# A change to a kernel

A Trainium2 kernel in raw Bass for eight cores. Each change is traced through the code before it is run; then its result is given, and at the end why.

## The inputs

From the reference program:

~~~python
kernel_name = 'mk_xattn_ffn_d4_seqx_r8_2d1d85'
~~~

The reference program's inputs, by name, type and shape, before any split over the cores:

~~~text
x: float32 [16, 64, 512]
ctx_4096: float32 [16, 64, 512]
mask_BxSxS2_ff0: float32 [16, 64, 64]
mask_1x1xSxS2_ff0: float32 [1, 1, 64, 64]
L0_xattn_Wq_w: float32 [512, 512]
L0_xattn_Wq_b: float32 [512]
L0_xattn_Wk_w: float32 [512, 512]
L0_xattn_Wk_b: float32 [512]
L0_xattn_fn_w: float32 [512]
L0_xattn_qn_w: float32 [512]
L0_xattn_kn_w: float32 [512]
L0_ffn_base_W: float32 [512, 512]
L0_ffn_gate_W: float32 [28, 512]
L0_ffn_lora_A: float32 [28, 8, 512]
L0_ffn_lora_B: float32 [28, 512, 8]
L1_xattn_wq: float32 [512, 4096]
L1_xattn_wk: float32 [512, 1024]
L1_xattn_wv: float32 [512, 1024]
L1_xattn_wo: float32 [4096, 512]
L1_ffn_weight_packed: int32 [8192, 16]
L1_ffn_weight_scale: float16 [8192, 1]
L1_ffn_weight_var_mask: bool [8192]
L1_ffn_bias: float32 [512]
L2_xattn_Wq: float32 [4096, 512]
L2_xattn_Wk: float32 [1024, 512]
L2_xattn_Wv: float32 [1024, 512]
L2_xattn_Wo: float32 [512, 4096]
L2_xattn_q_norm_w: float32 [128]
L2_xattn_k_norm_w: float32 [128]
L2_ffn_router_w: float32 [4, 512]
L2_ffn_A: float32 [4, 16, 512]
L2_ffn_B: float32 [4, 512, 16]
L3_xattn_Wq: float32 [512, 4096]
L3_xattn_Wk: float32 [512, 512]
L3_xattn_Wv: float32 [512, 512]
L3_xattn_Wo: float32 [4096, 512]
L3_ffn_W_base: float32 [512, 512]
L3_ffn_b_base: float32 [512]
L3_ffn_A_w: float32 [16, 512]
L3_ffn_B_w: float32 [512, 16]
L3_ffn_router_w: float32 [8, 512]
L3_ffn_cores: float32 [8, 16, 16]
~~~

## The kernel

This version passes the check below. Parts that the changes do not touch are left out, as marked.

~~~python
from contextlib import ExitStack
import concourse.bass as bass
import numpy as np
from concourse import mybir
F32 = mybir.dt.float32
F32R = mybir.dt.float32r
F16 = mybir.dt.float16
I32 = mybir.dt.int32
U32 = mybir.dt.uint32
U8 = mybir.dt.uint8
ALU = mybir.AluOpType
ACT = mybir.ActivationFunctionType
AX_X = mybir.AxisListType.X
P = 128
CORES = 8
B, S, D = 16, 64, 512
BPC = B // CORES
KC = D // P
HD = 128
HEADS = 32
GH = 4
GROUPS = HEADS // GH
NEG = -1.0e30
NKV = 8 * HD
C_BLK, C_COS, C_SIN, C_IOTA, C_END = 0, 128, 256, 384, 416
LAYERS = ("L1", "L2", "L3")
LAG_Q, LAG_S, LAG_P, LAG_O = 1, 2, 3, 4
STEPS = GROUPS + LAG_O
class Ffn:
    def __init__(self, name, phase, base, bias, experts, rank, mix, scale):
        self.name, self.phase, self.base, self.bias, self.experts, self.rank = name, phase, base, bias, experts, rank
        self.mix, self.scale = mix, scale
        self.wide = experts * rank
        self.chunks = 2 if self.wide > P else 1
        self.chunk = self.wide // self.chunks if self.chunks > 1 else P
        self.down = (rank if mix else self.wide) + experts
# ... lines 37 to 40 left out
FFNS = {f.name: f for f in (F0, F1, F2, F3)}
def layer_blocks(lay):
    out = []
    for i in range(STEPS):
        if i < GROUPS:
            out.append((lay, "q", i))
        if lay == "L3" and i == 0:
            out += [("L3", "k", "x"), ("L3", "v", "x")]
        if 0 <= i - LAG_O:
            out.append((lay, "o", i - LAG_O))
    return out
STREAM = [("L0", "q"), ("L0", "k"), ("L1", "k", 0), ("L1", "k", 1), ("L1", "v", 0), ("L1", "v", 1)]
# ... lines 53 to 55 left out
def weight_of(block):
    return block[:2] if block[0] == "L3" and block[1] != "q" and block[1] != "o" else block
WEIGHTS = list(dict.fromkeys(weight_of(b_) for b_ in STREAM if b_[0] != "F1"))
F1_BLOCK = STREAM.index(("F1", "base"))
RAW, SPLIT = 5, 4
AHEAD = 3
BLOCK = KC * D
DENSE = [b_ for b_ in STREAM if b_[1] in ("k", "q", "v")]
GATES = ["F0", "F2", "F3"]
for f_, before_ in (("F0", ("L2", "v", 0)), ("F2", ("L3", "k", "ctx")), ("F3", ("L3", "q", GROUPS - 1))):
    DENSE.insert(DENSE.index(before_) + 1, (f_, "gate"))
SPLIT_PHASES = [0, 1, 2, 3, 4, 6, 7]
GATE_PHASES = [FFNS[f_].phase for f_ in GATES]
TURNS = [("x", 0), ("L0", "q"), ("L0", "k"), ("L1", "k", 0), ("L1", "k", 1), ("x", 1), ("x", 2)]
# ... lines 70 to 72 left out
NORMED = [d_ for d_ in DENSE if d_[0] == "L2" and d_[1] in "kq"]
ROWS = [t_ for t_ in TURNS if t_[0] in ("L0", "L1", "L2", "L3")]
ROTATED = [t_ for t_ in ROWS if t_[0] == "L1"]
POOL_ADDS = [("L1", "k", 1)] + [("L1", "q", g_) for g_ in range(LAG_O, GROUPS)]
GROUP_USES = {lay_: [(lay_, g_) for g_ in range(GROUPS)] for lay_ in LAYERS}
SCORES = ["L0"] + GROUP_USES["L1"] + GROUP_USES["L2"] + GROUP_USES["L3"] + ["F3"]
PTURNS = ["L0", "F0"] + GROUP_USES["L1"] + GROUP_USES["L2"] + ["F2"] + GROUP_USES["L3"] + ["F3"]
TRANSPOSED = GROUP_USES["L1"] + GROUP_USES["L2"]
OUTS = GROUP_USES["L1"] + GROUP_USES["L2"] + GROUP_USES["L3"]
SUMS = ["L0", "F0", "L1", "F1", "L2", "F2", "L3", "F3"]
def build(nc, a, out):
    with ExitStack() as ctx:
        def sb(name, cols, dt=F32):
            return ctx.enter_context(nc.sbuf_tensor(name, [P, cols], dt))
        def sem(name):
            return ctx.enter_context(nc.semaphore(name))
        bank = [ctx.enter_context(nc.psum_tensor(f"bank{i}", [P, 512], F32)) for i in range(8)]
        dense_bank, turn_bank, score_bank, pt_bank, o_bank, sum_bank = bank[0:2], bank[2], bank[3], bank[4], bank[5:7], bank[7]
        x = sb("x", D)
        xn = sb("xn", D)
        xT, cT = [[sb(f"{n}_{p}", KC * P, F32R)[:, :].rearrange("p (c r) -> p c r", c=KC) for p in ("hi", "lo")] for n in ("xT", "cT")]
        raw = [sb(f"w_raw{i}", BLOCK) for i in range(RAW)]
        split = [[sb(f"w_{p}{i}", BLOCK, F32R) for p in ("hi", "lo")] for i in range(SPLIT)]
        l0_rows = sb("l0_rows", 2 * D)
        c_nat, feat = l0_rows[:, 0:D], l0_rows[:, D:2 * D]
        x32 = c_nat
        gate_w = sb("gate_w", KC * F0.down)
        identity, cst = sb("identity", P), sb("cst", C_END)
        bq_row, bk_row, fn_row = sb("bq_row", D), sb("bk_row", D), sb("fn_row", D)
        m1, m2 = sb("m1", 4 * S), sb("m2", 4 * S)
        up = {"F0": sb("up_F0", 2 * D), "F2": sb("up_F2", D), "F3": sb("up_F3", D)}
        cores = sb("cores", P)
        rows = [sb(f"rows{i}", D) for i in range(2)]
        rope_a, rope_b = sb("rope_a", D), sb("rope_b", D)
        squares = rope_b
        kT = [sb(f"kT{i}", NKV) for i in range(2)]
        v = [sb(f"v{i}", BPC * NKV) for i in range(2)]
        qT = [sb(f"qT{i}", GH * P) for i in range(2)]
        s_sb = sb("s_sb", 512)
        st_sb = sb("st_sb", 2 * P)
        probs = [sb(f"probs{i}", 512) for i in range(2)]
        pT = [sb(f"pT{i}", 512) for i in range(2)]
        oT = [[sb(f"oT_{p}{i}", GH * P, F32R)[:, :].rearrange("p (h r) -> p h r", h=GH) for p in ("hi", "lo")] for i in range(2)]
        hm = sb("hm", 2 * P)
        mT = sb("mT", P)
        packed, scale16, mask_words = sb("packed", 2 * D, I32), sb("scale16", 2 * D, F16), sb("mask_words", D // 2, I32)
        nib, scales = up["F0"][:, :].bitcast(I32), l0_rows[:, :]
        mask8 = mask_words[:, :].bitcast(U8)
        small = sb("small", 192)
        idx8 = sb("idx8", 8, U32)
        ident = identity[:, :]
# ... lines 124 to 150 left out
        o_full, o_hi, o_lo, wo_done = sem("o_full"), sem("o_hi"), sem("o_lo"), sem("wo_done")
# ... lines 152 to 158 left out
        zeroed, norm_ready = sem("zeroed"), sem("norm_ready")
        dve_step = sem("dve_step")
        def nth(uses, use):
            return uses.index(use) + 1
        def slot_loads(n):
            return len([m for m in range(n + 1) if m % RAW == n % RAW and m != F1_BLOCK])
        def at(*block_):
            return STREAM.index(block_)
        def summed(name):
            if name in LAYERS:
                return wo_done, nth(OUTS, (name, GROUPS - 1))
            return sum_full, nth([u for u in SUMS if u not in LAYERS], name)
        def used(n):
            block_ = STREAM[n]
            if block_[1] == "o":
                return wo_done, nth(OUTS, (block_[0], block_[2]))
            if block_[1] == "base":
                return summed(block_[0])
            return dense_full, nth(DENSE, block_)
        HALVES = [slice(0, BLOCK // 2), slice(BLOCK // 2, BLOCK)]
        def chunks(n):
            return [t[:, :].rearrange("p (c n) -> p c n", c=KC) for t in split[n % SPLIT]]
        def heads(ap):
            return ap.rearrange("p (h d) -> p h d", h=GH)
        def turned(ap):
            return ap.rearrange("p (c r) -> p c r", r=P)
        x_banks = (turn_bank, pt_bank)
        def l3_rows(of):
            return [(b if of == "x" else 1 - b, slice(b * S, (b + 1) * S)) for b in range(BPC)]
        START_TURNS = ("ctx", "feat")
        def split_with_q(lay, i):
            if lay != "L2":
                return [at(lay, "q", i) + AHEAD] if i < GROUPS else []
            if i == GROUPS:
                return [at(lay, "o", i - LAG_O) + AHEAD - 1]
            return [at(lay, "q", i) + AHEAD - 1] if 0 < i < GROUPS else []
        def split_with_o(lay, i):
            return [at(lay, "o", i - LAG_O) + AHEAD - (lay == "L2" and i < GROUPS)] if i >= LAG_O else []
        def last_group(lay):
            return lay, GROUPS - 1
        def phase_of(use):
            return SUMS.index(use if use in SUMS else use[0])
        def scored(use):
            return (st_full, nth(TRANSPOSED, use)) if use in TRANSPOSED else (s_full, nth(SCORES, use))
        block = ctx.enter_context(nc.Block())
        @block.sync
        def _(sp):
            sp.dma_start(x[:, :], a["x"]).then_inc(s_x, 16)
            sp.dma_start(c_nat, a["ctx"]).then_inc(s_ctx, 16)
            for n, name in enumerate(STREAM):
                if name == ("L0", "k"):
                    sp.dma_start(fn_row[:, :], a["fn"].partition_broadcast(P)).then_inc(s_fn, 16)
                if name == ("L1", "k", 1):
                    sp.dma_start(bq_row[:, :], a["bq"].partition_broadcast(P)).then_inc(s_row[0], 16)
                if name == ("L1", "v", 0):
                    sp.dma_start(bk_row[:, :], a["bk"].partition_broadcast(P)).then_inc(s_row[1], 16)
                    sp.dma_start(qk_raw, a["qkw"]).then_inc(s_row[1], 16)
                    sp.dma_start(cst[:, :], a["cst"]).then_inc(s_cst, 16)
                if name == ("F0", "base"):
                    sp.dma_start(gate_w[:, :], a["gF0"]).then_inc(s_gate, 16)
                    sp.dma_start(up["F0"][0:F0.chunk, :], a["upF0"]).then_inc(s_up0, 16)
                if name == ("L1", "q", 0):
                    sp.dma_start(m1[:, :], a["m1"]).then_inc(s_mask, 16)
                    sp.dma_start(m2[:, :], a["m2"]).then_inc(s_mask, 16)
                    sp.dma_start(norms, a["norms"]).then_inc(s_mask, 16)
                if name == ("L1", "q", 0):
                    sp.dma_start(packed[:, :], a["packed"]).then_inc(s_f1, 16)
                    sp.dma_start(scale16[:, :], a["scale16"]).then_inc(s_f1, 16)
                    sp.dma_start(mask_words[:, :], a["mask8"]).then_inc(s_f1, 16)
                if name == ("L1", "q", 5):
                    sp.dma_start(up["F2"][:, :], a["upF2"]).then_inc(s_up, 16)
                    sp.dma_start(up["F3"][:, :], a["upF3"]).then_inc(s_up, 16)
                    sp.dma_start(cores[:, :], a["cores"]).then_inc(s_up, 16)
                if name in (("L1", "q", 4), ("L3", "q", 4)):
                    f = F2 if name[0] == "L1" else F3
                    sp.wait_ge(dense_full, nth(DENSE, ((F0 if f is F2 else F2).name, "gate")))
                    sp.dma_start(gate_w[:, 0:KC * f.down], a["g" + f.name]).then_inc(s_gate, 16)
                if name == ("L1", "q", 4):
                    sp.wait_ge(x_added, nth(SUMS, "L0"))
                    sp.dma_start(bq_row[:, :], a["biasF1"].partition_broadcast(P)).then_inc(s_bias[0], 16)
                    sp.dma_start(bk_row[:, :], a["biasF3"].partition_broadcast(P)).then_inc(s_bias[1], 16)
                if n == F1_BLOCK:
                    continue
                if n >= RAW:
                    sp.wait_ge(w_lo, n - RAW + 1)
                sp.dma_start(raw[n % RAW][:, :], a["w"][WEIGHTS.index(weight_of(name))]).then_inc(raw_loaded[n % RAW], 16)
            sp.wait_ge(x_added, nth(SUMS, "F3"))
            sp.dma_start(out, x[:, :]).then_inc(s_out, 16)
            sp.wait_ge(s_out, 16)
        @block.gpsimd
        def _(pool):
            pool.memset(eps5, 1e-5)
            pool.memset(eps6, 1e-6).then_inc(eps_ready, 1)
            pool.memset(hm[:, :], 0.0)
            for area in v:
                ins = pool.memset(area[:, :], 0.0)
            ins.then_inc(zeroed, 1)
            rope_after = {at(*use) + AHEAD: [use] for use in POOL_ADDS if use[1] == "q"}
            rope_after[at("L1", "v", 1)] = [use for use in POOL_ADDS if use[1] == "k"]
            for n, name in enumerate(STREAM):
                for use in rope_after.get(n, []):
                    m = ROWS.index(use)
                    pool.wait_ge(rotated, nth(ROTATED, use))
                    pool.wait_ge(turn_full, nth(TURNS, ROWS[m - 2]))
                    nc.gpsimd.tensor_tensor(rows[m % 2][:, :], rope_a[:, :], rope_b[:, :], ALU.add).then_inc(rows_ready, 1)
                for f, after in ((F1, ("F1", "base")), (F3, ("F3", "base"))):
                    if name == after:
                        pool.wait_ge(xn_ready, f.phase + 1)
                        pool.wait_ge(s_bias[f is F3], 16)
                        row = bk_row if f is F3 else bq_row
                        nc.gpsimd.tensor_tensor(x[:, :], x[:, :], row[:, :], ALU.add).then_inc(bias_added, 1)
        @block.scalar
        def _(act):
            def high_half(n, j):
                if n >= len(STREAM):
                    return
                if n == F1_BLOCK:
                    act.wait_ge(f1_ready, 2 * j + 2)
                elif j == 0:
                    act.wait_ge(raw_loaded[n % RAW], 16 * slot_loads(n))
                if j == 0 and n >= SPLIT:
                    act.wait_ge(*used(n - SPLIT))
                half = HALVES[j]
                nc.scalar.activation(split[n % SPLIT][0][:, half], raw[n % RAW][:, half], ACT.Copy).then_inc(w_hi, 1)
            def high_w(n):
                high_half(n, 0)
                high_half(n, 1)
            steps = [0]
            def chain(ins):
                steps[0] += 1
                ins.then_inc(act_step, 1)
                act.wait_ge(act_step, steps[0])
            def root(dst, src, scale, eps, done):
                chain(nc.scalar.activation(dst, src, ACT.Ln, scale=scale, bias=eps))
                nc.scalar.activation(dst, dst, ACT.Exp, scale=-0.5).then_inc(done, 1)
            def norm_x(phase):
                act.wait_ge(var_x, phase + 1)
                root(rstd, mv[:, 1:2], 1.0, eps5, root_x)
            def norm_heads(use):
                act.wait_ge(var_heads, nth(NORMED, use))
                root(rn, ss, 1.0 / HD, eps5, root_heads)
            def high_turned(use, dst):
                n = START_TURNS.index(use)
                act.wait_ge(start_full, n + 1)
                nc.scalar.activation(dst, turned(o_bank[n][:, :]), ACT.Copy).then_inc(start_hi, 1)
            def by_half(area, j):
                return area[:, j * 2:j * 2 + 2, :]
            def x_turned(phase, j):
                if j == 0:
                    act.wait_ge(x_half, phase + 1)
                else:
                    act.wait_ge(turn_full, nth(TURNS, ("x", phase)))
                return turned(x_banks[j][:, 0:2 * P])
            def high_x(phase):
                for j in range(2):
                    src = x_turned(phase, j)
                    nc.scalar.activation(by_half(xT[0], j), src, ACT.Copy).then_inc(x_hi, 1)
            def plain_x(phase):
                for j in range(2):
                    src = x_turned(phase, j)
                    ins = nc.scalar.activation(by_half(turned(x32), j), src, ACT.Copy)
                    ins.then_inc(turn_free if phase == F2.phase and j else x_plain, 1)
            def copy_turned(use, dst, src, scale=1.0):
                act.wait_ge(turn_full, nth(TURNS, use))
                nc.scalar.activation(dst, src, ACT.Copy, scale=scale).then_inc(turn_free, 1)
            def turned_keys(lay, j):
                use = (lay, "k", j)
                src = heads(turn_bank[:, :])
                if lay != "L3":
                    if lay == "L2":
                        act.wait_ge(norm_ready, 1)
                    copy_turned(use, heads(kT[LAYERS.index(lay)][:, j * D:(j + 1) * D]), src, norm_w if lay == "L2" else 1.0)
                    return
                act.wait_ge(st_full, nth(TRANSPOSED, last_group("L1")))
                act.wait_ge(turn_full, nth(TURNS, use))
                dst = kT[0][:, :].rearrange("p (h b k) -> p h b k", h=4, b=BPC)
                for i, (b, place) in enumerate(l3_rows(j)):
                    ins = nc.scalar.activation(dst[:, :, b, place], src[:, :, i * S:(i + 1) * S], ACT.Copy)
                ins.then_inc(turn_free, 1)
            def values(lay, j):
                use = (lay, "v", j)
                n = DENSE.index(use)
                act.wait_ge(dense_full, n + 1)
                act.wait_ge(zeroed, 1)
                src = dense_bank[n % 2]
                if lay == "L3":
                    act.wait_ge(o_full, nth(OUTS, last_group("L1")))
                    for b, place in l3_rows(j):
                        ins = nc.scalar.activation(v[0][place, b * D:(b + 1) * D], src[place, :], ACT.Copy)
                else:
                    for b in range(BPC):
                        place = slice((1 - b) * S, (2 - b) * S)
                        ins = nc.scalar.activation(v[LAYERS.index(lay)][place, b * NKV + j * D:b * NKV + (j + 1) * D], src[place, :], ACT.Copy)
                ins.then_inc(dense_free[n % 2], 1)
            def square_heads(use):
                n = DENSE.index(use)
                act.wait_ge(dense_full, n + 1)
                act.wait_ge(rows_ready, ROWS.index(use))
                nc.scalar.activation(squares[:, :], dense_bank[n % 2][:, :], ACT.Square).then_inc(squared, 1)
            def exp_scores(use, width, scale, total=None):
                act.wait_ge(s_shift, nth(SCORES, use))
                sv = s_sb[:, 0:width]
                if total is None:
                    nc.scalar.activation(sv, sv, ACT.Exp, scale=scale).then_inc(s_exp, 1)
                else:
                    nc.scalar.activation(sv, sv, ACT.Exp, scale=scale, accum_out=total).then_inc(s_exp, 1)
            def copy_probs(use, width=512, rows_=P, scale=1.0):
                n = PTURNS.index(use)
                act.wait_ge(pt_full, n + 1)
                if n >= 2 and PTURNS[n - 2] in OUTS:
                    act.wait_ge(o_full, nth(OUTS, PTURNS[n - 2]))
                elif n >= 2:
                    act.wait_ge(*summed(PTURNS[n - 2]))
                nc.scalar.activation(pT[n % 2][0:rows_, 0:width], pt_bank[0:rows_, 0:width], ACT.Copy, scale=scale).then_inc(pt_ready, 1)
            def copy_scores_t(use):
                n = TRANSPOSED.index(use)
                act.wait_ge(st_full, n + 1)
                act.wait_ge(s_full, SCORES.index(use))
                nc.scalar.activation(st_sb[:, :], score_bank[:, 2 * P:4 * P], ACT.Copy).then_inc(st_ready, 1)
            def high_o(use):
                n = OUTS.index(use)
                act.wait_ge(o_full, n + 1)
                if n >= 2:
                    act.wait_ge(wo_done, n - 1)
                dst = oT[n % 2][0].rearrange("p h (b r) -> p b h r", b=BPC)
                nc.scalar.activation(dst, o_bank[n % 2][:, :].rearrange("p (b h r) -> p b h r", b=BPC, h=GH), ACT.Copy).then_inc(o_hi, 1)
            nc.scalar.preload_act_table_set("natural_log_exp_and_others")
            act.dma_start(ident, a["ident"]).then_inc(s_ident, 16)
            act.wait_ge(eps_ready, 1)
            norm_x(0)
            act.wait_ge(s_ctx, 16)
            nc.scalar.activation(squares[:, :], c_nat, ACT.Square, accum_out=feat_ss).then_inc(squared, 1)
            act.wait_ge(squared, 1)
            root(feat_r, feat_ss, 1.0 / D, eps6, root_l0)
            high_x(0)
            high_w(at("L0", "q"))
            high_turned("ctx", cT[0])
            high_turned("feat", oT[0][0])
            high_w(at("L0", "k"))
# ... lines 398 to 419 left out
            def ffn(f, between=None):
                act.wait_ge(gate_in, 2 + ("F0", "F2", "F3").index(f.name) + 1)
                if f.mix:
                    nc.scalar.activation(gates[:, 0:f.experts], gates[:, 0:f.experts], ACT.Exp, accum_out=gate_a).then_inc(gate_out, 1)
                else:
                    nc.scalar.activation(gate_e, gate_d, ACT.Exp).then_inc(gate_out, 1)
                if between:
                    between()
                copy_probs(f.name, f.chunks * P, f.chunk, 1.0 if f.mix else f.scale)
                if f.mix:
                    act.wait_ge(s_full, nth(SCORES, f.name))
                    nc.scalar.activation(mT[:, :], score_bank[:, 0:P], ACT.Copy, scale=f.scale).then_inc(mx_ready, 1)
            def copy_queries(use):
                n = OUTS.index(use)
                if n >= 2:
                    act.wait_ge(*scored(OUTS[n - 2]))
                copy_turned((use[0], "q", use[1]), qT[n % 2][:, :].rearrange("p (b h r) -> p h b r", b=BPC, h=GH),
                            turn_bank[:, :].rearrange("p (h b r) -> p h b r", h=GH, b=BPC))
# ... lines 438 to 522 left out
            def between():
                turned_keys("L3", "ctx")
                high_half(at("L3", "k", "x"), 0)
# ... lines 526 to 537 left out
        def _(dve):
            steps = [0]
            def mark(ins):
                steps[0] += 1
                ins.then_inc(dve_step, 1)
                return steps[0]
            def chain(ins):
                dve.wait_ge(dve_step, mark(ins))
            def low_w(n):
                if n >= len(STREAM):
                    return
                dve.wait_ge(w_hi, 2 * n + 2)
                hi, lo = split[n % SPLIT]
                nc.vector.tensor_tensor(lo[:, :], raw[n % RAW][:, :], hi[:, :].bitcast(F32), ALU.subtract).then_inc(w_lo, 1)
            def low_turned(use, hi, lo):
                n = START_TURNS.index(use)
                dve.wait_ge(start_hi, n + 1)
                nc.vector.tensor_tensor(lo, turned(o_bank[n][:, :]), hi.bitcast(F32), ALU.subtract).then_inc(start_lo, 1)
            def low_x(phase):
                for j in range(2):
                    dve.wait_ge(x_hi, 2 * SPLIT_PHASES.index(phase) + j + 1)
                    of = lambda area: area[:, 2 * j:2 * j + 2, :]
                    nc.vector.tensor_tensor(of(xT[1]), turned(x_banks[j][:, 0:2 * P]), of(xT[0]).bitcast(F32), ALU.subtract)\
                        .then_inc(turn_free if j else x_lo, 1)
            def layer_norm(phase, between=None):
                chain(nc.vector.bn_stats(stats, x[:, :]))
                nc.vector.bn_aggr(mv, stats).then_inc(var_x, 1)
                if between:
                    between()
                dve.wait_ge(root_x, phase + 1)
                if phase >= 1:
                    dve.wait_ge(turn_full, nth(TURNS, ("x", phase - 1)))
                nc.vector.tensor_scalar(xn[:, :], x[:, :], mv[:, 0:1], rstd, ALU.subtract, ALU.mult).then_inc(xn_ready, 1)
            def add_sum(name, biases=0):
                if biases:
                    dve.wait_ge(bias_added, biases)
                dve.wait_ge(*summed(name))
                nc.vector.tensor_tensor(x[:, :], sum_bank[:, :], x[:, :], ALU.add).then_inc(x_added, 1)
                dve.wait_ge(x_added, nth(SUMS, name))
            def rows_of(use):
                n = ROWS.index(use)
                if n >= 1:
                    dve.wait_ge(rows_ready, n)
                if n >= 2:
                    dve.wait_ge(turn_full, nth(TURNS, ROWS[n - 2]))
                return rows[n % 2][:, :]
            def rope(use):
# ... lines 585 to 594 left out
                nc.vector.tensor_tensor(tb[:, :, 0:h2], src[:, :, h2:HD], table(C_SIN, h2), ALU.mult)
                nc.vector.tensor_tensor(tb[:, :, h2:HD], src[:, :, 0:h2], table(C_SIN + h2, h2), ALU.mult).then_inc(rotated, 1)
                dve.wait_ge(rotated, nth(ROTATED, use))
                dve.sem_inc(dense_free[n % 2], 1)
                if use not in POOL_ADDS:
                    nc.vector.tensor_tensor(dst, rope_a[:, :], rope_b[:, :], ALU.add).then_inc(rows_ready, 1)
            def norm_heads(use):
                n = DENSE.index(use)
                dst = rows_of(use)
                dve.wait_ge(squared, 3 + nth(NORMED, use))
                nc.vector.tensor_reduce(ss, heads(squares[:, :]), AX_X, ALU.add).then_inc(var_heads, 1)
                dve.wait_ge(root_heads, nth(NORMED, use))
                nc.vector.tensor_tensor(heads(dst), heads(dense_bank[n % 2][:, :]), rn.unsqueeze(2).to_broadcast([P, GH, HD]), ALU.mult)\
                    .then_inc(rows_ready, 1)
                dve.wait_ge(rows_ready, nth(ROWS, use))
                dve.sem_inc(dense_free[n % 2], 1)
            def copy_rows(use):
                n = DENSE.index(use)
                dst = rows_of(use)
                dve.wait_ge(dense_full, n + 1)
                nc.vector.tensor_copy(dst, dense_bank[n % 2][:, :]).then_inc(rows_ready, 1)
                dve.wait_ge(rows_ready, nth(ROWS, use))
                dve.sem_inc(dense_free[n % 2], 1)
            def take_rows(use):
                {"L1": rope, "L2": norm_heads, "L3": copy_rows}[use[0]](use)
            def gates_top2(f, bank_):
# ... lines 621 to 627 left out
                chain(nc.vector.max(top8, logits))
                nc.vector.tensor_tensor(gate_d, top8[:, 1:2], top8[:, 0:1], ALU.subtract).then_inc(gate_in, 1)
                chain(nc.vector.max_index(idx8[:, :], top8, logits))
                chain(nc.vector.tensor_copy(idxf, idx8[:, 0:2]))
# ... lines 632 to 640 left out
            def gates_all(f, bank_):
                e, r = f.experts, f.rank
                chain(nc.vector.tensor_reduce(gate_d, bank_[:, r:r + e], AX_X, ALU.max))
                nc.vector.tensor_scalar(gates[:, 0:e], bank_[:, r:r + e], gate_d, None, ALU.subtract).then_inc(gate_in, 1)
                dve.wait_ge(gate_out, 3)
                chain(nc.vector.reciprocal(gate_r, gate_a))
                return bank_[:, 0:r].unsqueeze(1).to_broadcast([P, e, r])
            def middle(f):
                n = DENSE.index((f.name, "gate"))
                dve.wait_ge(dense_full, n + 1)
                dve.wait_ge(zeroed, 1)
                h = (gates_all if f.mix else gates_top2)(f, dense_bank[n % 2])
                e = f.experts
                nc.vector.scalar_tensor_tensor(out=hm[:, 0:f.wide].rearrange("p (e r) -> p e r", e=e), in0=h, scalar=gate_r,
                                               in1=gates[:, 0:e].unsqueeze(2).to_broadcast([P, e, f.rank]),
                                               op0=ALU.mult, op1=ALU.mult).then_inc(p_ready, 1)
                dve.wait_ge(p_ready, nth(PTURNS, f.name))
                dve.sem_inc(dense_free[n % 2], 1)
            def f1_nibbles(part):
                if part:
                    chain(nc.vector.tensor_scalar(packed[:, :], packed[:, :], 15, None, ALU.bitwise_and))
                else:
                    chain(nc.vector.tensor_scalar(nib, packed[:, :], 4, 15, ALU.logical_shift_right, ALU.bitwise_and))
            def f1_scales(part):
                if part:
                    chain(nc.vector.tensor_tensor(scales, scale16[:, :], scales, ALU.mult))
                else:
                    dve.wait_ge(s_f1, 3 * 16)
                    chain(nc.vector.tensor_scalar(scales, mask8, 0.5, 0.5, ALU.mult, ALU.add))
            def f1_weight(half):
                dve.wait_ge(w_lo, F1_BLOCK - RAW + 1)
                dst = raw[F1_BLOCK % RAW][:, HALVES[half]].rearrange("p (s n) -> p s n", s=2)
                of_half = slice(half * D, (half + 1) * D)
                for part, src in enumerate((packed[:, :], nib)):
                    nc.vector.scalar_tensor_tensor(out=dst[:, part, :], in0=src[:, of_half], scalar=-8.0, in1=scales[:, of_half],
                                                   op0=ALU.add, op1=ALU.mult).then_inc(f1_ready, 1)
# ... lines 677 to 687 left out
            def l0_rows_of(j):
                return rows[ROWS.index(("L0", j)) % 2][:, :]
            def add_bias(j, row):
                n = DENSE.index(("L0", j))
                dve.wait_ge(dense_full, n + 1)
                nc.vector.tensor_tensor(l0_rows_of(j), dense_bank[n % 2][:, :], row[:, :], ALU.add).then_inc(gate_in, 1)
                dve.wait_ge(gate_in, n + 1)
                dve.sem_inc(dense_free[n % 2], 1)
            def scale_rows(j):
                dve.wait_ge(root_l0, 2 + ("q", "k").index(j))
                nc.vector.tensor_scalar(l0_rows_of(j), l0_rows_of(j), r0[j], None, ALU.mult).then_inc(rows_ready, 1)
# ... lines 699 to 720 left out
            chain(nc.vector.tensor_reduce(mx[:, 0:1], sv, AX_X, ALU.max))
            nc.vector.tensor_scalar(sv, sv, mx[:, 0:1], None, ALU.subtract).then_inc(s_shift, 1)
            dve.wait_ge(s_exp, 1)
            chain(nc.vector.reciprocal(rc[:, 0:1], sm[:, 0:1]))
# ... lines 725 to 729 left out
            def attend(lay):
# ... lines 731 to 733 left out
                def shift_scores(use):
                    dve.wait_ge(p_ready, PTURNS.index(use))
                    dve.wait_ge(s_full, nth(SCORES, use))
                    src = score_bank[:, 0:4 * w].rearrange("p (j k) -> p j k", j=4)
                    if not wide:
                        m = m1 if lay == "L1" else m2
                        nc.vector.scalar_tensor_tensor(out=s_sb[:, 0:4 * w], in0=score_bank[:, 0:4 * w], scalar=float(HD) ** -0.5, in1=m[:, :],
                                                       op0=ALU.mult, op1=ALU.add).then_inc(s_free, 1)
                        dve.wait_ge(s_free, nth(SCORES, use))
                        src = sv
                    chain(nc.vector.tensor_reduce(mx, src, AX_X, ALU.max))
                    nc.vector.tensor_tensor(sv, src, mx.unsqueeze(2).to_broadcast([P, 4, w]), ALU.subtract).then_inc(s_shift, 1)
                def low_o(use):
                    n = OUTS.index(use)
                    dve.wait_ge(o_hi, n + 1)
                    hi, lo = [o.rearrange("p h (b r) -> p b h r", b=BPC) for o in oT[n % 2]]
                    nc.vector.tensor_tensor(lo, o_bank[n % 2][:, :].rearrange("p (b h r) -> p b h r", b=BPC, h=GH), hi.bitcast(F32),
                                            ALU.subtract).then_inc(o_lo, 1)
                def probabilities(use):
                    dve.wait_ge(s_exp, nth(SCORES, use))
                    chain(nc.vector.tensor_reduce(sm, sv, AX_X, ALU.add))
                    chain(nc.vector.reciprocal(rc, sm))
                    n = OUTS.index(use)
                    if n >= 2:
                        dve.wait_ge(pt_full, nth(PTURNS, OUTS[n - 2]))
                    dst = probs[n % 2][:, 0:4 * w].rearrange("p (j k) -> p j k", j=4)
                    nc.vector.tensor_tensor(dst, sv, rc.unsqueeze(2).to_broadcast([P, 4, w]), ALU.mult).then_inc(p_ready, 1)
                for i in range(STEPS):
                    if 0 <= i - LAG_O and i < GROUPS:
# ... lines 763 to 843 left out
        def _(pe):
            def stream(dst, n, lhs, first, last, high=None, low=None, between={}):
                whi, wlo = chunks(n)
                def high_low():
                    for c in range(KC):
                        if c == 0:
                            pe.wait_ge(w_lo, n + 1)
                        yield nc.tensor.matmul(dst, lhs(c)[0], wlo[:, c, :], start=False, stop=last and not low and c == KC - 1)
                def low_high():
                    for c in range(KC):
                        if low:
                            low(c)
                        yield nc.tensor.matmul(dst, lhs(c)[1], whi[:, c, :], start=False, stop=last and bool(low) and c == KC - 1)
# ... lines 857 to 862 left out
                def both():
                    yield from high_low() if low else low_high()
                    yield from low_high() if low else high_low()
# ... lines 866 to 869 left out
            def high_of(phase):
                def wait(c):
                    if c % 2 == 0:
                        pe.wait_ge(x_hi, 2 * SPLIT_PHASES.index(phase) + c // 2 + 1)
                return wait
            def low_of(phase):
                def wait(c):
                    if c == 0:
                        pe.wait_ge(x_lo, SPLIT_PHASES.index(phase) + 1)
                    elif c == 2:
                        pe.wait_ge(turn_free, nth(TURNS, ("x", phase)))
                return wait
            def x_rows(c):
                return [p[:, c, :] for p in xT]
            def ctx_rows(c):
                return [p[:, c, :] for p in cT]
            def dense(use, lhs, phase=None, between={}):
                n = DENSE.index(use)
                w = STREAM.index(use)
                if n >= 2:
                    pe.wait_ge(dense_free[n % 2], (n - 2) // 2 + 1)
                waits = (high_of(phase), low_of(phase)) if phase is not None else (None, None)
                stream(dense_bank[n % 2][:, :], w, lhs, True, True, *waits, between).then_inc(dense_full, 1)
            def gate(f):
                n = DENSE.index((f.name, "gate"))
# ... lines 895 to 905 left out
                ins.then_inc(dense_full, 1)
            def turn(use, src, every_second=False):
                n = TURNS.index(use)
                if n >= 1:
                    pe.wait_ge(turn_free, n)
                for c in range(KC):
                    if every_second:
                        part = src[:, (c // 2) * 256:(c // 2 + 1) * 256].rearrange("p (r s) -> p s r", s=2)[:, c % 2, :]
                    else:
                        part = src[:, c * P:(c + 1) * P]
                    dst = turn_bank[:, c * P:(c + 1) * P]
                    if use[0] == "x":
                        dst = x_banks[c // 2][:, (c % 2) * P:(c % 2 + 1) * P]
                    ins = nc.tensor.transpose(dst, part, ident)
                    if c == KC // 2 - 1 and use[0] == "x":
                        ins.then_inc(x_half, 1)
                ins.then_inc(turn_full, 1)
            def turn_start(use, src):
                for c in range(KC):
                    ins = nc.tensor.transpose(o_bank[START_TURNS.index(use)][:, c * P:(c + 1) * P], src[:, c * P:(c + 1) * P], ident)
                ins.then_inc(start_full, 1)
            def turn_x(phase):
                if phase:
                    pe.wait_ge(pt_ready, max([0] + [nth(PTURNS, u) for u in PTURNS if phase_of(u) < phase]))
                pe.wait_ge(xn_ready, phase + 1)
                turn(("x", phase), xn[:, :], phase == F1.phase)
            def turn_rows(use):
                pe.wait_ge(rows_ready, nth(ROWS, use))
                turn(use, rows[ROWS.index(use) % 2][:, :])
            def base(f, last, between={}):
                return stream(sum_bank[:, :], STREAM.index((f.name, "base")), x_rows, True, last, high_of(f.phase), low_of(f.phase), between)
            def turn_middle(f):
                n = PTURNS.index(f.name)
                pe.wait_ge(p_ready, n + 1)
                pe.wait_ge(pt_ready, n)
                for c in range(f.chunks):
                    ins = nc.tensor.transpose(pt_bank[0:f.chunk, c * P:(c + 1) * P], hm[:, c * f.chunk:(c + 1) * f.chunk], ident)
                ins.then_inc(pt_full, 1)
            def mix(f):
                n = PTURNS.index(f.name)
                pe.wait_ge(s_up, 3 * 16)
                pe.wait_ge(pt_ready, n + 1)
                nc.tensor.matmul(score_bank[:, 0:P], cores[:, :], pT[n % 2][:, 0:P], start=True, stop=True).then_inc(s_full, 1)
            def experts_up(f):
                n = PTURNS.index(f.name)
                pe.wait_ge(*((s_up0, 16) if f is F0 else (s_up, 3 * 16)))
                pe.wait_ge(pt_ready, n + 1)
                if f.mix:
                    pe.wait_ge(mx_ready, 1)
                mid = mT if f.mix else pT[n % 2]
                for c in range(f.chunks):
                    ins = nc.tensor.matmul(sum_bank[:, :], mid[0:f.chunk, c * P:(c + 1) * P], up[f.name][0:f.chunk, c * D:(c + 1) * D],
                                           start=not f.base and c == 0, stop=c == f.chunks - 1)
                ins.then_inc(sum_full, 1)
            def keep_clock(times):
                for _ in range(times):
                    nc.tensor.matmul(score_bank[:, :], cT[0][:, 0, :], cT[0].rearrange("p c r -> p (c r)"), start=True, stop=True)
# ... lines 963 to 968 left out
            dense(("L0", "q"), x_rows, 0)
            pe.wait_ge(start_lo, len(START_TURNS))
            dense(("L0", "k"), lambda c: [o[:, c, :] for o in oT[0]])
            dense(("L1", "k", 0), ctx_rows)
# ... lines 973 to 982 left out
            pe.wait_ge(p_ready, 1)
            nc.tensor.transpose(pt_bank[:, 0:P], s_sb[:, 0:P], ident).then_inc(pt_full, 1)
            turn_rows(("L1", "k", 0))
            pe.wait_ge(pt_ready, 1)
            nc.tensor.matmul(sum_bank[:, :], pT[0][:, 0:P], feat, start=True, stop=True).then_inc(sum_full, 1)
            turn_rows(("L1", "k", 1))
            dense(("L2", "v", 0), ctx_rows)
# ... lines 990 to 997 left out
            def attend(lay):
# ... lines 999 to 1001 left out
                for i in range(STEPS):
                    def scores(g):
                        use = (lay, g)
                        keys = "x" if wide else 0 if g < GROUPS // 2 else 1
                        pe.wait_ge(turn_free, max(nth(TURNS, u) for u in ((lay, "q", g), (lay, "k", keys))))
                        q = qT[OUTS.index(use) % 2]
                        if wide:
                            pe.wait_ge(s_shift, SCORES.index(use))
                            for j in range(4):
                                at = (g // 2) * 2 * P + (j // 2) * P
                                for h in range(2):
                                    ins_ = nc.tensor.matmul(score_bank[h * S:(h + 1) * S, j * P:(j + 1) * P], q[:, j * P + h * S:j * P + (h + 1) * S],
                                                           kT[0][:, at:at + P], start=True, stop=True)
                            ins_.then_inc(s_full, 1)
                        else:
                            pe.wait_ge(s_free, SCORES.index(use))
                            for b in range(BPC):
                                rows_, at = (1 - b) * S, g * P + (1 - b) * S
                                ins_ = nc.tensor.matmul(score_bank[rows_:rows_ + S, 2 * P:4 * P], kT[LAYERS.index(lay)][:, at:at + S],
                                                       q[:, b * 256:(b + 1) * 256], start=True, stop=True)
                            ins_.then_inc(st_full, 1)
                    def output(g):
                        n = OUTS.index((lay, g))
                        pe.wait_ge(pt_ready, nth(PTURNS, (lay, g)))
                        if n >= 2:
                            pe.wait_ge(o_lo, n - 1)
                        p_ = pT[PTURNS.index((lay, g)) % 2]
                        for b in range(BPC):
                            of_b = v[0][:, b * D + (g // 2) * HD:][:, 0:HD] if wide else v[LAYERS.index(lay)][:, b * NKV + g * HD:][:, 0:HD]
                            ins_ = nc.tensor.matmul(o_bank[n % 2][:, b * 256:(b + 1) * 256], of_b, p_[:, b * 256:(b + 1) * 256] if wide else p_[:, 0:256],
                                                    start=True, stop=True)
                        ins_.then_inc(o_full, 1)
                    def turn_probs(g):
                        n = PTURNS.index((lay, g))
                        slot = OUTS.index((lay, g)) % 2
                        pe.wait_ge(p_ready, n + 1)
                        pe.wait_ge(pt_ready, n)
                        for j in range(4 if wide else 2):
                            ins_ = nc.tensor.transpose(pt_bank[:, j * P:(j + 1) * P], probs[slot][:, j * P:(j + 1) * P], ident)
                        ins_.then_inc(pt_full, 1)
                    if 0 <= i - LAG_O and i < GROUPS:
                        output(i - LAG_O)
# ... lines 1044 to 1062 left out
                    if 0 <= i - LAG_O:
# ... lines 1064 to 1070 left out
                        def next_parts():
                            output(g + 1)
                            if i < GROUPS + LAG_S - 1:
                                scores(i + 1 - LAG_S)
                        if GROUPS - 1 <= i < STEPS - 1:
                            ahead[3] = next_parts
                        o_waits = [lambda c: c == 0 and pe.wait_ge(o_hi, n + 1), lambda c: c == 0 and pe.wait_ge(o_lo, n + 1)]
                        stream(sum_bank[:, :], STREAM.index((lay, "o", g)), lambda h: [o[:, h, :] for o in oT[n % 2]], g == 0, g == GROUPS - 1,
                               *o_waits, ahead).then_inc(wo_done, 1)
# ... lines 1080 to 1105 left out
def kernel(**inputs):
# ... lines 1107 to 1109 left out
    def by_input(m):
        return m.reshape(KC, P, m.shape[1]).transpose(1, 0, 2).reshape(P, KC * m.shape[1])
    def pad(m, n):
        out = np.zeros((n,) + m.shape[1:], m.dtype)
        out[:m.shape[0]] = m
        return out
# ... lines 1116 to 1125 left out
    for lay, (q, o, k, v) in by_layer.items():
# ... lines 1127 to 1138 left out
    cst[:, C_COS:C_COS + HD] = np.tile(np.concatenate([np.cos(ang), np.cos(ang)], axis=1), (BPC, 1))
    cst[:, C_SIN:C_SIN + HD] = np.tile(np.concatenate([-np.sin(ang), np.sin(ang)], axis=1), (BPC, 1))
# ... lines 1141 to 1147 left out
    shared = {
# ... lines 1149 to 1156 left out
        "m2": np.tile(m2, (2, 4)),
# ... lines 1158 to 1168 left out
    for core in range(CORES):
        own = slice(core * BPC, (core + 1) * BPC)
        m1 = np.tile(f["mask_BxSxS2_ff0"][own][::-1].transpose(1, 0, 2).reshape(S, BPC * S), (2, 2))
# ... lines 1172 to 1175 left out
    aps = {k: nc.dram_tensor(f"in_{k}", v.shape, mybir.dt.from_np(v.dtype), kind="ExternalInput").ap() for k, v in maps[0].items()}
    out = nc.dram_tensor("out_x", (P, D), F32, kind="ExternalOutput").ap()
# ... lines 1178 to 1181 left out
~~~

## The check

Each version is built for the chip and then run in the instruction-level simulator with its race detector on. The run must end, and the outputs must be finite and agree with the reference within bounds. A version can fail by a data race, a semaphore race, a deadlock, NaN or inf, wrong values, a read of memory that it has not written, or a refusal by the build. The simulator fills memory that was never written with NaN and refuses most reads of bytes that still belong to an earlier tile. The race detector takes semaphore waits and drains, with what follows from them, as order. Queue order serves between TensorE's matmuls and transposes, except in the row-tile case below; on another engine it does not order a compute instruction's write after an earlier compute instruction's read, whatever the distance. It also counts as data races, when nothing orders them, two engines on one PSUM bank and 32-partition quadrant, reads included; two matmuls from different row tiles of one tiling mode into one bank and quadrant; and two Pool instructions in which different Q7 cores both read or both write the same 16 partitions, the cores being counted from each operand's start partition. A wait on an engine's compute instruction covers its earlier compute instructions. Most reads of SBUF or PSUM bytes last written under another tensor's name are refused, padding included.

## Change 1, to the kernel above

~~~diff
--- before.py
+++ after.py
@@ -86,8 +86,10 @@
             return ctx.enter_context(nc.sbuf_tensor(name, [P, cols], dt))
         def sem(name):
             return ctx.enter_context(nc.semaphore(name))
-        bank = [ctx.enter_context(nc.psum_tensor(f"bank{i}", [P, 512], F32)) for i in range(8)]
-        dense_bank, turn_bank, score_bank, pt_bank, o_bank, sum_bank = bank[0:2], bank[2], bank[3], bank[4], bank[5:7], bank[7]
+        o_banks = ctx.enter_context(nc.psum_tensor("o_banks", [P, 2 * 512], F32))
+        bank = [ctx.enter_context(nc.psum_tensor(f"bank{i}", [P, 512], F32)) for i in range(6)]
+        dense_bank, turn_bank, score_bank, pt_bank, sum_bank = bank[0:2], bank[2], bank[3], bank[4], bank[5]
+        o_by_batch = o_banks[:, :].rearrange("p (b s f) -> p s b f", b=BPC, s=2)
         x = sb("x", D)
         xn = sb("xn", D)
         xT, cT = [[sb(f"{n}_{p}", KC * P, F32R)[:, :].rearrange("p (c r) -> p c r", c=KC) for p in ("hi", "lo")] for n in ("xT", "cT")]
@@ -106,7 +108,7 @@
         rope_a, rope_b = sb("rope_a", D), sb("rope_b", D)
         squares = rope_b
         kT = [sb(f"kT{i}", NKV) for i in range(2)]
-        v = [sb(f"v{i}", BPC * NKV) for i in range(2)]
+        v = [sb(f"v{i}", NKV) for i in range(2)]
         qT = [sb(f"qT{i}", GH * P) for i in range(2)]
         s_sb = sb("s_sb", 512)
         st_sb = sb("st_sb", 2 * P)
@@ -249,10 +251,7 @@
         def _(pool):
             pool.memset(eps5, 1e-5)
             pool.memset(eps6, 1e-6).then_inc(eps_ready, 1)
-            pool.memset(hm[:, :], 0.0)
-            for area in v:
-                ins = pool.memset(area[:, :], 0.0)
-            ins.then_inc(zeroed, 1)
+            pool.memset(hm[:, :], 0.0).then_inc(zeroed, 1)
             rope_after = {at(*use) + AHEAD: [use] for use in POOL_ADDS if use[1] == "q"}
             rope_after[at("L1", "v", 1)] = [use for use in POOL_ADDS if use[1] == "k"]
             for n, name in enumerate(STREAM):
@@ -300,7 +299,7 @@
             def high_turned(use, dst):
                 n = START_TURNS.index(use)
                 act.wait_ge(start_full, n + 1)
-                nc.scalar.activation(dst, turned(o_bank[n][:, :]), ACT.Copy).then_inc(start_hi, 1)
+                nc.scalar.activation(dst, turned(o_banks[:, n * D:(n + 1) * D]), ACT.Copy).then_inc(start_hi, 1)
             def by_half(area, j):
                 return area[:, j * 2:j * 2 + 2, :]
             def x_turned(phase, j):
@@ -339,16 +338,13 @@
                 use = (lay, "v", j)
                 n = DENSE.index(use)
                 act.wait_ge(dense_full, n + 1)
-                act.wait_ge(zeroed, 1)
                 src = dense_bank[n % 2]
                 if lay == "L3":
                     act.wait_ge(o_full, nth(OUTS, last_group("L1")))
                     for b, place in l3_rows(j):
                         ins = nc.scalar.activation(v[0][place, b * D:(b + 1) * D], src[place, :], ACT.Copy)
                 else:
-                    for b in range(BPC):
-                        place = slice((1 - b) * S, (2 - b) * S)
-                        ins = nc.scalar.activation(v[LAYERS.index(lay)][place, b * NKV + j * D:b * NKV + (j + 1) * D], src[place, :], ACT.Copy)
+                    ins = nc.scalar.activation(v[LAYERS.index(lay)][:, j * D:(j + 1) * D], src[:, :], ACT.Copy)
                 ins.then_inc(dense_free[n % 2], 1)
             def square_heads(use):
                 n = DENSE.index(use)
@@ -381,7 +377,7 @@
                 if n >= 2:
                     act.wait_ge(wo_done, n - 1)
                 dst = oT[n % 2][0].rearrange("p h (b r) -> p b h r", b=BPC)
-                nc.scalar.activation(dst, o_bank[n % 2][:, :].rearrange("p (b h r) -> p b h r", b=BPC, h=GH), ACT.Copy).then_inc(o_hi, 1)
+                nc.scalar.activation(dst, o_by_batch[:, n % 2, :, :].rearrange("p b (h r) -> p b h r", h=GH), ACT.Copy).then_inc(o_hi, 1)
             nc.scalar.preload_act_table_set("natural_log_exp_and_others")
             act.dma_start(ident, a["ident"]).then_inc(s_ident, 16)
             act.wait_ge(eps_ready, 1)
@@ -552,7 +548,7 @@
             def low_turned(use, hi, lo):
                 n = START_TURNS.index(use)
                 dve.wait_ge(start_hi, n + 1)
-                nc.vector.tensor_tensor(lo, turned(o_bank[n][:, :]), hi.bitcast(F32), ALU.subtract).then_inc(start_lo, 1)
+                nc.vector.tensor_tensor(lo, turned(o_banks[:, n * D:(n + 1) * D]), hi.bitcast(F32), ALU.subtract).then_inc(start_lo, 1)
             def low_x(phase):
                 for j in range(2):
                     dve.wait_ge(x_hi, 2 * SPLIT_PHASES.index(phase) + j + 1)
@@ -747,7 +743,7 @@
                     n = OUTS.index(use)
                     dve.wait_ge(o_hi, n + 1)
                     hi, lo = [o.rearrange("p h (b r) -> p b h r", b=BPC) for o in oT[n % 2]]
-                    nc.vector.tensor_tensor(lo, o_bank[n % 2][:, :].rearrange("p (b h r) -> p b h r", b=BPC, h=GH), hi.bitcast(F32),
+                    nc.vector.tensor_tensor(lo, o_by_batch[:, n % 2, :, :].rearrange("p b (h r) -> p b h r", h=GH), hi.bitcast(F32),
                                             ALU.subtract).then_inc(o_lo, 1)
                 def probabilities(use):
                     dve.wait_ge(s_exp, nth(SCORES, use))
@@ -922,7 +918,7 @@
                 ins.then_inc(turn_full, 1)
             def turn_start(use, src):
                 for c in range(KC):
-                    ins = nc.tensor.transpose(o_bank[START_TURNS.index(use)][:, c * P:(c + 1) * P], src[:, c * P:(c + 1) * P], ident)
+                    ins = nc.tensor.transpose(o_banks[:, START_TURNS.index(use) * D + c * P:][:, 0:P], src[:, c * P:(c + 1) * P], ident)
                 ins.then_inc(start_full, 1)
             def turn_x(phase):
                 if phase:
@@ -1027,8 +1023,9 @@
                             pe.wait_ge(o_lo, n - 1)
                         p_ = pT[PTURNS.index((lay, g)) % 2]
                         for b in range(BPC):
-                            of_b = v[0][:, b * D + (g // 2) * HD:][:, 0:HD] if wide else v[LAYERS.index(lay)][:, b * NKV + g * HD:][:, 0:HD]
-                            ins_ = nc.tensor.matmul(o_bank[n % 2][:, b * 256:(b + 1) * 256], of_b, p_[:, b * 256:(b + 1) * 256] if wide else p_[:, 0:256],
+                            keys = slice(0, P) if wide else slice((1 - b) * S, (2 - b) * S)
+                            of_b = v[0][:, b * D + (g // 2) * HD:][:, 0:HD] if wide else v[LAYERS.index(lay)][keys, g * HD:(g + 1) * HD]
+                            ins_ = nc.tensor.matmul(o_by_batch[:, n % 2, b, :], of_b, p_[keys, b * 256:(b + 1) * 256] if wide else p_[keys, 0:256],
                                                     start=True, stop=True)
                         ins_.then_inc(o_full, 1)
                     def turn_probs(g):
~~~

### Trace

1. Hunks in order.
- PSUM: `o_banks` [P, 1024] F32 (4 KiB, two banks) comes first; `bank` shrinks to six; `sum_bank` becomes `bank[5]`; `o_by_batch` views `(b s f)` as `p s b f`.
- `v` areas shrink from 2·1024 to 1024 columns each.
- Pool: the `v` memsets go; `hm`'s memset now carries `zeroed`.
- `high_turned`, `low_turned`, `turn_start`: `o_bank[n]` becomes columns n·512 onward of `o_banks`.
- `values`: the wait on `zeroed` goes; one 128-partition copy replaces two half copies for L1 and L2.
- `high_o`, `low_o`: read `o_by_batch[:, n % 2]`.
- `output`: 64-key operands for the narrow layers, with batch b going to `o_by_batch[:, n % 2, b, :]`.

2. PSUM geometry. With b=2, s=2, f=256, column = b·512 + s·256 + f. One bank holds 512 fp32, so batch b lies in bank b, and slot s is the left or right half of both banks. Total is 2 + 6 = 8 banks, which fits. The 4 KiB tensor is allocated first, so it starts on a bank edge. Before the change slot n%2 was a bank of its own; now consecutive outputs share both banks. That moves the question to order (step 8).

3. Start turns. `turn_start` writes columns n·512 + c·128, so "ctx" fills bank 0 and "feat" bank 1, as before. `high_turned` and `low_turned` read the same range after `start_full` and `start_hi`. The later reuse by L1's outputs sits behind `pe.wait_ge(start_lo, len(START_TURNS))`. Each read is of bytes written under the name `o_banks`.

4. `v` contents. For L1, the old copies put src rows 64:128 in batch 0's area and rows 0:64 in batch 1's, zeros elsewhere. The new copy keeps all 128 rows at columns j·512:(j+1)·512; j=0 and j=1 fill 1024 columns. `output` takes keys 64:128 for b=0 and 0:64 for b=1, at g·128. For g=7 that ends at 1024, in range. The dropped products were zeros times probabilities, so the sums agree. For L3 the columns are b·512 to (b+1)·512, at most 1024. "x" writes rows 0:64 of b=0 and 64:128 of b=1, "ctx" writes the two others, so all of `v[0]` is rewritten. The wait on `o_full` of L1's last group still precedes that write.

5. Removed memsets and wait. Could anything read unwritten `v`? The narrow reads cover rows and columns written in step 4. `zeroed` still rises by one, from `hm`'s own memset, and `middle` waits for it before writing `hm`. The ACT wait on `zeroed` protected only the `v` areas. No unwritten read appears.

6. Operand legality. Stationary `v[keys, 128 columns]` and moving `p_[keys, 0:256]` begin on the same partition, 64 or 0, and have K=64. Output is 256 fp32 columns within one bank. `high_o` reads p, b, h, r with steps 512, 64, 1; it spans two banks in one instruction, which the Trainium skill's advanced details allow for reads. The vector subtract has one PSUM input and at most three free dims. Nothing here is refused by a stated rule.

7. Row tiles. b=0 uses rows 64:128 and lands only in bank 0; b=1 uses rows 0:64 and lands only in bank 1. Output n+1 repeats the same pairing, so no two different row tiles of the 64-row mode meet in a bank. L3 uses K=128, another mode. `o_full` hangs on the last matmul; a wait on it covers the earlier one. `start=True` clears accumulation bits in the bank but not the finished data of the other slot, and nothing accumulates there. These accesses close.

8. Output n+1 against the readers of output n. `output` waits `o_lo >= n - 1`, that is, low parts of outputs 0 to n−2. With slots sharing banks, the reads of output n−1 also matter, by ACT in `high_o` and by DVE in `low_o`: the Trainium skill's PSUM page has two engines on one bank and quadrant collide even at disjoint columns. Steps by hand in L1:
- i=4: `output(0)` at the top, then the stream of ("L1","o",0), whose waits are `o_hi >= 1` and `o_lo >= 1`.
- i=5: `output(1)` follows that stream on the same queue, so low part 0 is finished. Ordered.
- i=6 likewise: `o_lo >= 2` was waited for at i=5. Ordered.
- i=7: `output(3)` is ordered. Then `GROUPS - 1 <= i < STEPS - 1` holds, and `ahead[3] = next_parts` puts `output(4)` inside the stream of g=3.

9. Where inside the stream? `both` yields `high_low` and then `low_high` when `low` is given, and `o_lo >= n + 1` is called only in `low_high` at c=0. The number 3 points to the first four matmuls; the lines applying `between` are left out. On that reading `output(4)` is issued after `o_hi >= 4`, which clears ACT's read of output 3, but before `o_lo >= 4`. Its own wait is `o_lo >= 3`, covering outputs 0 to 2. So no direct wait separates PE's writes to slot 0 of both banks from DVE's `low_o(3)`, which reads slot 1 of both.

10. Could an indirect order close it? `output(4)` waits `pt_ready` for (L1,4), which follows `pt_full`, which follows `p_ready` for that group from DVE's `probabilities(4)`. If DVE issues `low_o(3)` before `probabilities(4)`, that wait covers it. The DVE step order lies in the left-out part of `attend`; only the head `if 0 <= i - LAG_O and i < GROUPS` is printed. `probabilities` itself waits for `s_exp` and an older `pt_full`, neither of which needs low part 3. So printed lines supply no such order. ACT's `copy_probs(4)` also waits on nothing from `low_o(3)`.

11. The tail repeats it: at i=8 to 10 `output(5)`, `output(6)` and `output(7)` are issued inside the streams of g=4 to 6, each with a wait one output short. L2 and L3 run the same loop. A related pair is ACT's `high_o(n+1)` against DVE's `low_o(n)`: both now read both banks, and order follows if output n+1 came after `low_o(n)`. At layer ends the stream of g=7 waits for `o_lo`, so the next layer's `output(0)` is ordered.

12. Weighing. Values, coverage, space and row tiles come out sound. The exposed spot is `output(g + 1)` in `next_parts`: two slots that used to be separate banks now share both, while `pe.wait_ge(o_lo, n - 1)` still guards only the older slot. Only an unseen DVE order could close it. The forecast is a PSUM bank conflict between TensorE writing output g+1 and the Vector engine still subtracting output g, first possible at L1's step 7, with a real chance that hidden order saves it.

Verdict before the run: it fails with a data race (chance of passing: 43 in 100).

### Result

The version failed with a data race.

~~~text
PsumBankConflict: PSUM bank conflict (core 0): PE WRITE(o_banks) and the earlier DVE READ(o_banks) both use PSUM bank 0, partitions 0-31, and nothing orders them: the earlier instruction is DVE instruction #134 and engine PE is only synchronized with DVE instructions through #132.
Prior Instruction I-1318 : DVE TensorTensor wait:S[o_hi]>=4 out=[dt.float32r@oT_lo1_set:[[512, 128], [64, 2], [128, 4], [1, 64]]] in=[dt.float32@o_banks_set+256:[[1024, 128], [512, 2], [1, 256]], dt.float32@oT_hi1_set:[[512, 128], [64, 2], [128, 4], [1, 64]]] op=AluOpType.subtract  update:S[o_lo]++1
Current Instruction I-2501 :  PE Matmult wait:S[o_lo]>=3 out=[dt.float32@o_banks_set:[[1024, 128], [1, 256]]] in=[dt.float32@pT0_set+32768:[[512, 64], [1, 256]], dt.float32@v0_set+66048:[[1024, 64], [1, 128]]] start_tensor_calc=True stop_tensor_calc=True tile_size=(64, 128) tile_position=(64, 0) 
~~~

## Trying a fix

Steps 8 and 9 found this: I-2501 is `output(4)`, batch 0, waiting only for `o_lo>=3`; I-1318 is `low_o(3)`, DVE #134, beyond #132. It still reads the other half of bank 0. A repair must make each output wait for its predecessor's low part, inside `output`.

~~~diff
--- before.py
+++ after.py
@@ -1020,6 +1020,6 @@
                         n = OUTS.index((lay, g))
                         pe.wait_ge(pt_ready, nth(PTURNS, (lay, g)))
-                        if n >= 2:
-                            pe.wait_ge(o_lo, n - 1)
+                        if n >= 1:
+                            pe.wait_ge(o_lo, n)
                         p_ = pT[PTURNS.index((lay, g)) % 2]
                         for b in range(BPC):
~~~

Output n now follows `low_o(n - 1)`, and through `o_hi` also `high_o(n - 1)`; `high_o(n)` then follows `low_o(n - 1)` through `o_full`, closing step 11's pair. The risk is a deadlock, should unseen DVE work before `low_o(3)` need output or scores from `next_parts`. Only DVE #133 lies between, too little for a whole `shift_scores`, so likely not. Another hidden conflict remains possible. Chance of passing: 78 in 100.

The patched version passed the check.

The run confirms that `pe.wait_ge(o_lo, n)` orders the reported pair and brings no deadlock; the patched version was not run on a chip. It cures the fault and keeps the shared banks. Given up is the overlap of `output(g + 1)` with `low_o(g)`. No printed line shows what DVE #133 is, so the absence of a deadlock rests on the run. That the wait must stand inside `output` was too strict. It could also stand in `next_parts`, before `output(g + 1)`, since the outputs issued at the top of a step already follow the `o_lo` wait of the stream before them.

## Why change 1 failed

The deciding rule stands in the Trainium skill's PSUM page: two engines on one bank and quadrant collide, disjoint columns included. The checker applies the same rule. Before change 1, consecutive outputs had `o_bank[0]` and `o_bank[1]` to themselves, so a wait that covered only the older slot was enough. A run on a chip would be harmed if the two overlap: the page gives `PSUM_COLLISION`, status 1004 and mostly wrong data for the reader.

The trace in hindsight. The forecast of the trace was right, and steps 8 to 10 decided it.

Step 9's placement of `between`, and its order after `o_hi >= 4`, rested on left-out lines; step 10 left the DVE order open. The result settles that one: the path through `p_ready` does not reach the subtract.

Step 11's second hazard, `high_o(n+1)` against `low_o(n)`, was not reported. In the patched version it is closed: `high_o` waits on `o_full`, and output n+1 now waits for `o_lo` of output n.

To carry over. When two slots that were separate PSUM banks become halves of shared banks, recount each producer's wait against the readers of the other slot too. Look first where an output is issued early, inside another stream, since queue position no longer supplies the missing order there.
